# A change to a kernel

A Trainium2 kernel in Tile for eight cores. Each change is traced through the code before it is run; then its result is given, and at the end why.

## The inputs

From the reference program:

~~~python
kernel_name = 'mk_seq_postln_d2_jaxref_r8_f10104'
~~~

The reference program's inputs, by name, type and shape, before any split over the cores:

~~~text
L0_attn_hidden_states: bfloat16 [2, 1024, 256]
L0_attn_Wqkv_w: bfloat16 [4096, 256]
L0_attn_Wqkv_b: bfloat16 [4096]
L0_attn_lambda_q1: bfloat16 [128]
L0_attn_lambda_k1: bfloat16 [128]
L0_attn_lambda_q2: bfloat16 [128]
L0_attn_lambda_k2: bfloat16 [128]
L0_attn_subln_w: bfloat16 [256]
L0_attn_out_w: bfloat16 [256, 2048]
L0_attn_out_b: bfloat16 [256]
L0_ffn_W1: bfloat16 [1024, 256]
L0_ffn_W2: bfloat16 [256, 1024]
L0_ffn_W3: bfloat16 [1024, 256]
L1_attn_Wq: bfloat16 [256, 256]
L1_attn_bq: bfloat16 [256]
L1_attn_Wk: bfloat16 [256, 256]
L1_attn_bk: bfloat16 [256]
L1_attn_Wv: bfloat16 [256, 256]
L1_attn_bv: bfloat16 [256]
L1_attn_Wo: bfloat16 [256, 256]
L1_attn_bo: bfloat16 [256]
L1_ffn_w12: bfloat16 [8, 256, 256]
L1_ffn_w3: bfloat16 [8, 256, 128]
L1_ffn_router_w: bfloat16 [8, 256]
L1_ffn_expert_bias: bfloat16 [8]
L1_ffn_sw1: bfloat16 [1024, 256]
L1_ffn_sw2: bfloat16 [1024, 256]
L1_ffn_sw3: bfloat16 [256, 1024]
~~~

## The kernel

This version passes the check below. Parts that the changes do not touch are left out, as marked.

~~~python
import math
import numpy as np
import concourse.bass as bass
from concourse import mybir
from concourse.libnrt import (
    PhysicalAddress,
    get_dma_mask_from_physical,
    logical_to_physical_core_id,
)
BF = mybir.dt.bfloat16
HF = mybir.dt.float16
F32 = mybir.dt.float32
# ... lines 13 to 15 left out
POOL = mybir.EngineType.Pool
LAMBDA_INIT = 0.8 - 0.6 * math.exp(-0.3)
EPS = 1e-5
# ... lines 19 to 48 left out
def _transfer(pa, mask, sem, src, dst):
    return bass.RemoteDMATransfer(
        dma_engine_mask=mask,
        srcs=[src],
        dsts=[bass.Dst(dst, rid=pa.rid, pnc=pa.pnc, write_sem=sem)],
        alu_op=bass.HOSTGEN_ALU_COPY,
    )
def kernel(tc, ins, outs):
# ... lines 57 to 70 left out
    for hr in range(4):
# ... lines 72 to 74 left out
        for hr in range(4):
# ... lines 76 to 78 left out
    for hr in range(4):
# ... lines 80 to 82 left out
    for hr in range(4):
# ... lines 84 to 90 left out
        for ht in range(4):
# ... lines 92 to 106 left out
    with ExitStack() as es:
        wp = es.enter_context(tc.sbuf_pool(name="wp", bufs=1))
        sm = es.enter_context(tc.sbuf_pool(name="sm", bufs=3))
        wk = es.enter_context(tc.sbuf_pool(name="wk", bufs=2))
# ... lines 111 to 116 left out
        def S_tile():
            return pS.tile([128, 2, 512], F32, name="ps_s", tag="s")
        pool = {}
        def O_tile():
            return pool["o"].tile([128, 512], F32, name="ps_o", tag="o")
# ... lines 122 to 129 left out
        w1T = wp.tile([128, 2, 1024], BF, name="w1T")
        w3T = wp.tile([128, 2, 1024], BF, name="w3T")
        w2T = l0.tile([128, 8, 256], BF, name="w2T")
        sw1T = wp.tile([128, 2, 1024], BF, name="sw1T")
        sw2T = wp.tile([128, 2, 1024], BF, name="sw2T")
        sw3T = wp.tile([128, 8, 256], BF, name="sw3T")
        w12T = wp.tile([128, 2, 2048], BF, name="w12T")
# ... lines 137 to 161 left out
        ident, m0, hadt = (ct[:, 128 * i : 128 * i + 128] for i in range(3))
# ... lines 163 to 182 left out
        for f, t_, n in ((G, wqr, "Wq"), (G, wkr, "Wk"), (D, wvr, "Wv"), (D, wor, "Wo")):
            f(out=t_[:], in_=ins["L1_attn_" + n][:, :].rearrange("(a p) n -> p a n", p=128))
        bqk = wp.tile([128, 6], BF, name="bqk")
        for i, n in enumerate(("bq", "bk", "bv")):
            D(out=bqk[:, 2 * i : 2 * i + 2], in_=ins["L1_attn_" + n][:].rearrange("(a p) -> p a", p=128))
        bo = wp.tile([128, 256], BF, name="bo")
        D(out=bo[:], in_=ins["L1_attn_bo"][:].partition_broadcast(128))
        rwT = wp.tile([128, 2, 8], BF, name="rwT")
        for a in range(2):
            D(out=rwT[:, a, :], in_=ins["L1_ffn_router_w"][:, 128 * a : 128 * a + 128].rearrange("e p -> p e"))
        eb = wp.tile([128, 8], BF, name="eb")
        D(out=eb[:], in_=ins["L1_ffn_expert_bias"][:].partition_broadcast(128))
        onesf = wp.tile([128, 128], F32, name="onesf")
        nc.vector.memset(onesf[:], 1.0)
        warm = wp.tile([128, 512], BF, name="warm")
        nc.vector.memset(warm[:], 0.0)
# ... lines 199 to 213 stand in the diff
            )
            nc.vector.tensor_scalar(out=y[:].bitcast(I32), in0=y[:].bitcast(I32), scalar1=0x5F3759E0, scalar2=None, op0=ALU.add)
            for w in (v, v4):
                q = sm.tile([128, 1], F32, name="rs_q")
                nc.vector.scalar_tensor_tensor(out=q[:], in0=y[:], scalar=w[:], in1=y[:], op0=ALU.mult, op1=ALU.mult)
                z = sm.tile([128, 1], F32, name="rs_y")
# ... lines 220 to 234 stand in the diff
                nc.tensor.transpose(tp[:, e, :], src[:, 128 * e : 128 * e + 128], ident)
            nc.scalar.copy(dst, tp[:])
        vbase = (0, 672, 768, 128)
        v1p = [wp.tile([128, 4, 1408], HF, name=f"v1p{t}") for t in range(2)]
        def v_of(t, kk, h):
            g, r = divmod(h, 4)
            w0 = 160 * g + vbase[r] - 32 * r
            return v1p[t][:, kk, w0 : w0 + 128]
        for t in range(2):
            for kk in range(4):
                (nc.gpsimd if t else nc.vector).memset(v1p[t][:, kk], 0.0)
# ... lines 246 to 251 stand in the diff
        qkvbf = wp.tile([128, 6], F32, name="qkvbf")
        nc.vector.tensor_copy(qkvbf[:], qkvb[:])
        qT = [l0.tile([128, 4, 512], BF, name=f"qT{t}") for t in range(2)]
        kT = [l0.tile([128, 2, 512], BF, name=f"kT{t}") for t in range(2)]
# ... lines 256 to 258 left out
        def evac(dst, src, bcol, on_act):
            if on_act:
                nc.scalar.activation(dst, src, AF.Identity, bias=qkvbf[:, bcol : bcol + 1])
            else:
                nc.vector.tensor_scalar(out=dst, in0=src, scalar1=qkvbf[:, bcol : bcol + 1], scalar2=None, op0=ALU.add)
        def proj_k(qb):
            ps = S_tile()
            for m in range(2):
                for a in range(2):
                    nc.tensor.matmul(ps[:, m, :], lhsT=wkT[:, a, 128 * m : 128 * m + 128], rhs=xT[qb][:, a, :], start=a == 0, stop=a == 1)
            for m in range(2):
                evac(kT[qb][:, m, :], ps[:, m, :], 4 + m, False)
        def proj_q(qb, hp):
            ps = S_tile()
            for m in range(2):
                h = 2 * hp + m
                for a in range(2):
                    nc.tensor.matmul(
                        ps[:, m, :],
                        lhsT=wqT[:, a, 128 * h : 128 * h + 128],
                        rhs=xT[qb][:, a, :].rearrange("p (i j c) -> p i c j", i=4, c=4),
                        start=a == 0,
                        stop=a == 1,
# ... lines 282 to 289 stand in the diff
                    for a in range(2):
                        nc.tensor.matmul(ps[:, m, 0:256], lhsT=xT[qb][:, a, 128 * i : 128 * i + 128], rhs=wvT[:, a, :], start=a == 0, stop=a == 1)
                nc.vector.tensor_tensor(
                    out=va[qb][:, 2 * ih : 2 * ih + 2, 0:256],
                    in0=ps[:, :, 0:256],
                    in1=vb[:].unsqueeze(1).broadcast_to([128, 2, 256]),
                    op=ALU.add,
# ... lines 297 to 304 stand in the diff
                ps = S_tile()
                for m in range(2):
                    nc.tensor.matmul(
                        ps[:, m, c0:512],
                        lhsT=kT[kt // 4][:, m, 128 * (kt % 4) : 128 * (kt % 4) + 128],
                        rhs=qT[qb][:, 2 * hp + m, c0:512],
                        start=True,
                        stop=True,
                    )
                nc.scalar.activation(pt[:, :, c0:512], ps[:, :, c0:512], AF.Exp, scale=scale)
                if 128 * kt >= 512 * qb:
                    nc.vector.tensor_tensor(
                        out=pt[:, :, c0 : c0 + 128],
                        in0=pt[:, :, c0 : c0 + 128],
                        in1=m0.unsqueeze(1).broadcast_to([128, 2, 128]),
                        op=ALU.mult,
                    )
# ... lines 322 to 328 stand in the diff
                om = O_tile()
                o.append(om)
                for kt in range(i + 1):
                    nc.tensor.matmul(
                        om[:, 0:257],
                        lhsT=pts[qb, hp, kt][:, m, col : col + 128],
                        rhs=va[kt // 4][:, kt % 4, 0:257],
                        start=kt == 0,
                        stop=kt == i,
                    )
                nc.vector.reciprocal(rlall[:, i, hp, m : m + 1], om[:, 256:257])
                if m == 1:
                    t2 = sm.tile([128, 256], F32, name="t2")
# ... lines 342 to 356 stand in the diff
        snd = l0.tile([128, 8, 256], HF, name="snd")
        owT = l0.tile([128, 4, 256], HF, name="owT")
        def outproj(i):
            op = pool["x"].tile([128, 256], F32, name="op", tag="x")
# ... lines 361 to 367 stand in the diff
        cur = bA
        steps = []
        for st, h in enumerate((1, 2, 4)):
            sv = (w2T, bA, bB)[st][:].rearrange("p (n two h) d -> p n two h d", two=2, h=h)
            dv = (bA, bB, bA)[st][:].rearrange("p (n two h) d -> p n two h d", two=2, h=h)
            for n in range(8 // (2 * h)):
                for j in range(h):
                    for o_, op in ((0, ALU.add), (1, ALU.subtract)):
                        steps.append((dv[:, n, o_, j], sv[:, n, 0, j], sv[:, n, 1, j], op))
        def butterfly(n):
            for o_, a_, b_, op in steps[:n]:
                nc.gpsimd.tensor_tensor(out=o_, in0=a_, in1=b_, op=op)
            del steps[:n]
# ... lines 381 to 387 stand in the diff
            return es.enter_context(
                tc.collective(replica_groups=GROUPS, shared_outs=[r1[0][:], r1[1][:], G2[0][:], G2[1][:], ev[0][:], ev[1][:]], sems=6)
            )
        def group_send(make):
            for arm in tc.SwitchCoreId([POOL], n=128):
# ... lines 393 to 395 left out
                for pieces in make(me % 4):
                    cc.remote_dma_fused([_transfer(pa, m, sem.sem, src(r % 4), dst) for r, pa, m in tg for sem, src, dst in [pieces]])
        def send_partial(i):
            def make(me):
                yield (
                    cc.sems[i // 4],
                    lambda r: snd[32 * r : 32 * r + 32, i, :],
                    r1[i // 4][32 * (i % 4) : 32 * (i % 4) + 32, me, :],
                )
            group_send(make)
        qkb = wp.tile([128, 2, 4], F32, name="qkb")
        qcb = wp.tile([128, 4, 256], F32, name="qcb")
        wop = wp.tile([128, 4, 256], HF, name="wop")
        bvob = wp.tile([128, 256], F32, name="bvob")
        def l1_constants():
            for par in range(2):
                ps = pool["x"].tile([128, 4], F32, name="ps_b", tag="x")
                nc.tensor.matmul(ps[:], lhsT=cl[:, 128 + 128 * par : 256 + 128 * par], rhs=bqk[:, 0:4], start=True, stop=True)
                nc.vector.tensor_copy(qkb[:, :, par::2], ps[:].rearrange("p (n a) -> p n a", n=2))
                pw = O_tile()
                nc.tensor.matmul(pw[:], lhsT=cl[:, 128 + 128 * par : 256 + 128 * par], rhs=wor[:], start=True, stop=True)
                nc.vector.tensor_copy(wop[:, par::2, :], pw[:].rearrange("p (a n) -> p a n", a=2))
            nc.vector.tensor_scalar(out=qkb[:, 0, :], in0=qkb[:, 0, :], scalar1=0.25, scalar2=None, op0=ALU.mult)
            for ht in range(4):
                nc.gpsimd.tensor_scalar(out=qcb[:, ht, :], in0=cd[:, 256 * ht : 256 * ht + 256], scalar1=qkb[:, 0, ht : ht + 1], scalar2=None, op0=ALU.add)
            bvr = wp.tile([128, 2, 128], BF, name="bvr")
            nc.vector.tensor_copy(bvr[:], bqk[:, 4:6].unsqueeze(2).broadcast_to([128, 2, 128]))
            pb = pool["x"].tile([128, 256], F32, name="ps_bv", tag="x")
            for a in range(2):
                nc.tensor.matmul(pb[:], lhsT=bvr[:, a, :], rhs=wor[:, a, :], start=a == 0, stop=a == 1)
# ... lines 426 to 432 stand in the diff
        P_ = nc.gpsimd
        prep = []
        for t_, s_ in ((wqp, wqr), (wkp, wkr)):
            for a in range(2):
                prep.append((P_.memset, t_[:, a], 0.0))
                prep.append((P_.tensor_copy, t_[:, a, :, 0:16], s_[:, a, :].rearrange("p (h d) -> p h d", d=16)))
        prep.append((P_.tensor_copy, lself[:], cl[:, 0:128]))
        prep.append((P_.tensor_copy, hmf[:], cl[:, 1408:1420]))
        for t in range(2):
            prep.append((lambda o_, a_, b_: P_.tensor_tensor(out=o_, in0=a_, in1=b_, op=ALU.add), xob[:, t, :], xown[:, t, :], outb[:]))
        def l1_prep(n):
            for f, *args in prep[:n]:
                f(*args)
            del prep[:n]
        def lambdas():
            lp = wp.tile([128, 2], F32, name="lp")
            lv = lamt[:].rearrange("p (a b) -> p a b", b=2)
            nc.gpsimd.tensor_tensor(out=lp[:].unsqueeze(2), in0=lv[:, :, 0:1], in1=lv[:, :, 1:2], op=ALU.mult)
            lps = pool["x"].tile([128, 2], F32, name="lps", tag="x")
            nc.tensor.matmul(lps[:], lhsT=onesf[:], rhs=lp[:], start=True, stop=True)
            le = wp.tile([128, 2], F32, name="le")
            nc.scalar.activation(le[:], lps[:], AF.Exp)
            nc.gpsimd.tensor_scalar(out=nlam[:], in0=le[:, 0:1], scalar1=le[:, 1:2], scalar2=LAMBDA_INIT, op0=ALU.subtract, op1=ALU.add)
            subs = wp.tile([128, 2], F32, name="subs")
# ... lines 457 to 548 stand in the diff
        pool["o"] = es.enter_context(tc.psum_pool(name="pO2", bufs=2, reuse_waits="tile"))
        pool["x"] = es.enter_context(tc.psum_pool(name="pX2", bufs=2, reuse_waits="tile"))
        l1 = es.enter_context(tc.sbuf_pool(name="l1", bufs=1, reuse_waits="tile"))
# ... lines 552 to 558 stand in the diff
                        ps[:, 128 * ht : 128 * ht + 128], lhsT=wqp[:, a, 4 * ht : 4 * ht + 4, :], rhs=x2T[t][:, a, :], start=a == 0, stop=a == 1
                    )
            q2 = l1.tile([128, 4, 128], HF, name="q2", bufs=2)
            nc.vector.scalar_tensor_tensor(
                out=q2[:], in0=ps[:].rearrange("p (h j) -> p h j", h=4), scalar=0.25, in1=qcb[:, :, 128 * t : 128 * t + 128], op0=ALU.mult, op1=ALU.add
            )
            for hr in range(4):
                nc.vector.tensor_scalar(out=q2m[t][:, hr], in0=q2[:], scalar1=hmf[:, hr : hr + 1], scalar2=None, op0=ALU.mult)
        def l1_kv(t):
            G3 = l1.tile([128, 2, 512], HF, name="G3", bufs=2)
            for a in range(2):
                (nc.vector.tensor_copy if a else nc.gpsimd.tensor_copy)(
                    G3[:, a, :].rearrange("p (k r j) -> p r k j", r=4, j=32),
# ... lines 572 to 578 stand in the diff
                    out=k1[t][:, ht, :], in0=ps[:, :], scalar=qkb[:, 1, ht : ht + 1], in1=kc[:, 512 * t : 512 * t + 512], op0=ALU.add, op1=ALU.add
                )
            for kp in range(2):
                ps = S_tile()
                for j in range(2):
                    kt = 2 * kp + j
                    for a in range(2):
                        nc.tensor.matmul(ps[:, j, 0:256], lhsT=G3[:, a, 128 * kt : 128 * kt + 128], rhs=wvr[:, a, :], start=a == 0, stop=a == 1)
                for r in range(4):
                    src = ps[:, :, 0:256].rearrange("p j (g r d) -> p j g r d", r=4, d=16)[:, :, :, r, :]
                    dst = v1p[t][:, 2 * kp : 2 * kp + 2, vbase[r] : vbase[r] + 640].rearrange("p j (g w) -> p j g w", w=160)[:, :, :, 0:16]
# ... lines 590 to 596 stand in the diff
            nc.vector.tensor_tensor(out=dst, in0=dst, in1=m, op=ALU.mult)
        def l1_score(ps, t, kh, h, base):
            ht, hr = divmod(h, 4)
            for kk in range(4):
                lo = 32 * kk if kh == t else 0
                c0 = base + (starts[kk] if kh == t else 128 * kk)
                nc.tensor.matmul(
                    ps[:, c0 : c0 + 128 - lo], lhsT=k1[kh][:, ht, 128 * kk : 128 * kk + 128], rhs=q2m[t][:, hr, ht, lo:128], start=True, stop=kh != t or h >= STEEP
                )
                if kh == t and h < STEEP:
                    nc.tensor.matmul(ps[:, c0 : c0 + 32], lhsT=ident, rhs=cd[:, 1344:1376], start=False, stop=True)
        def l1_pv(ot, t, kh, h, pt, base, first, last):
            hr = h % 4
            for kk in range(4):
                lo = 32 * kk if kh == t else 0
                c0 = base + (starts[kk] if kh == t else 128 * kk)
                nc.tensor.matmul(
# ... lines 614 to 666 stand in the diff
            for a in range(2):
                nc.tensor.matmul(pl[:], lhsT=x3T[t][:, a, :], rhs=rwT[:, a, :], start=a == 0, stop=a == 1)
            sc = sm.tile([128, 8], F32, name="sc")
            nc.scalar.activation(sc[:], pl[:], AF.Tanh, scale=0.5)
            nc.vector.tensor_scalar(out=sc[:], in0=sc[:], scalar1=0.5, scalar2=0.5, op0=ALU.mult, op1=ALU.add)
            se = sm.tile([128, 8], F32, name="se")
            nc.vector.tensor_tensor(out=se[:], in0=sc[:], in1=eb[:], op=ALU.add)
            mx = sm.tile([128, 8], F32, name="mx")
            mi = sm.tile([128, 8], mybir.dt.uint32, name="mi")
            nc.vector.max_with_indices(out_max=mx[:], out_indices=mi[:], in_=se[:])
            mf = sm.tile([128, 8], F32, name="mf")
            nc.vector.tensor_copy(mf[:], mi[:])
            k0 = sm.tile([128, 8], F32, name="k0")
            nc.vector.scalar_tensor_tensor(out=k0[:], in0=hmf[:, 4:12], scalar=mf[:, 0:1], in1=sc[:], op0=ALU.is_equal, op1=ALU.mult)
            k1_ = sm.tile([128, 8], F32, name="k1_")
            nc.vector.scalar_tensor_tensor(out=k1_[:], in0=hmf[:, 4:12], scalar=mf[:, 1:2], in1=sc[:], op0=ALU.is_equal, op1=ALU.mult)
            nc.vector.tensor_tensor(out=k0[:], in0=k0[:], in1=k1_[:], op=ALU.add)
            su = sm.tile([128, 1], F32, name="su")
            nc.vector.reduce_sum(su[:], k0[:], axis=AX.X)
            nc.vector.tensor_scalar(out=su[:], in0=su[:], scalar1=1e-9, scalar2=None, op0=ALU.add)
# ... lines 687 to 737 stand in the diff
~~~

## The check

Each version is built for the chip and then run in the instruction-level simulator with its race detector on. The run must end, and the outputs must be finite and agree with the reference within bounds. A version can fail by a data race, a semaphore race, a deadlock, NaN or inf, wrong values, a read of memory that it has not written, or a refusal by the build. The simulator fills memory that was never written with NaN and refuses most reads of bytes that still belong to an earlier tile. Tile gives a tile its slot at its first write; tiles of one tag take their slots in the order in which the code first writes them, while other ready work may be reordered; a deadlock over slots is found when the kernel is built.

## Change 1, to the kernel above

~~~diff
--- before.py
+++ after.py
@@ -199,15 +199,17 @@
         wps = S_tile()
         for _ in range(9):
             nc.tensor.matmul(wps[:, 0, :], lhsT=warm[:, 0:128], rhs=warm[:], start=True, stop=True)
+        nhalf = wp.tile([128, 1], F32, name="nhalf")
+        nc.vector.memset(nhalf[:], -0.5)
         epst = wp.tile([128, 1], F32, name="epst")
         nc.vector.memset(epst[:], EPS)
         nc.scalar.preload_act_table_set("natural_log_exp_and_others")
         I32 = mybir.dt.int32
-        def rsqrt_eps(var):
+        def rsqrt_eps(var, eps, mul=1.0):
             v = sm.tile([128, 1], F32, name="rs_v")
-            nc.vector.tensor_scalar(out=v[:], in0=var, scalar1=16.0, scalar2=16.0 * EPS, op0=ALU.mult, op1=ALU.add)
+            nc.vector.tensor_scalar(out=v[:], in0=var, scalar1=16.0 * mul, scalar2=16.0 * eps, op0=ALU.mult, op1=ALU.add)
             v4 = sm.tile([128, 1], F32, name="rs_v4")
-            nc.vector.tensor_scalar(out=v4[:], in0=var, scalar1=4.0, scalar2=4.0 * EPS, op0=ALU.mult, op1=ALU.add)
+            nc.vector.tensor_scalar(out=v4[:], in0=var, scalar1=4.0 * mul, scalar2=4.0 * eps, op0=ALU.mult, op1=ALU.add)
             y = sm.tile([128, 1], F32, name="rs_y")
             nc.vector.tensor_scalar(
                 out=y[:].bitcast(I32), in0=v[:].bitcast(I32), scalar1=1, scalar2=-1, op0=ALU.logical_shift_right, op1=ALU.bitwise_xor
@@ -220,15 +222,20 @@
                 nc.vector.scalar_tensor_tensor(out=z[:], in0=q[:], scalar=3.0, in1=y[:], op0=ALU.subtract, op1=ALU.mult)
                 y = z
             return y
-        def layernorm(dst, src_ps, resid):
-            y = sm.tile([128, 256], F32, name="ln_y")
-            nc.vector.tensor_tensor(out=y[:], in0=src_ps, in1=resid, op=ALU.add)
+        def layernorm(dst, ps, mul=1.0, on_pool=True):
             st = sm.tile([128, 6], F32, name="ln_st")
-            nc.vector.bn_stats(out=st[:], in_=y[:])
+            nc.vector.bn_stats(out=st[:], in_=ps)
             mv = sm.tile([128, 2], F32, name="ln_mv")
             nc.vector.bn_aggr(out=mv[:], in_=st[:])
-            rs = rsqrt_eps(mv[:, 1:2])
-            nc.vector.tensor_scalar(out=dst, in0=y[:], scalar1=mv[:, 0:1], scalar2=rs[:], op0=ALU.subtract, op1=ALU.mult)
+            eps = EPS / mul**2
+            if on_pool:
+                v = sm.tile([128, 1], F32, name="ln_v")
+                nc.vector.tensor_scalar(out=v[:], in0=mv[:, 1:2], scalar1=eps, scalar2=None, op0=ALU.add)
+                rs = sm.tile([128, 1], F32, name="ln_rs")
+                nc.gpsimd.tensor_tensor(out=rs[:], in0=v[:], in1=nhalf[:], op=ALU.pow)
+            else:
+                rs = rsqrt_eps(mv[:, 1:2], eps)
+            nc.vector.tensor_scalar(out=dst, in0=ps, scalar1=mv[:, 0:1], scalar2=rs[:], op0=ALU.subtract, op1=ALU.mult)
         def transposed(src, dst):
             tp = pool["x"].tile([128, 2, 128], HF, name="tp", tag="x")
             for e in range(2):
@@ -246,6 +253,8 @@
             for b0 in vbase:
                 ones = v1p[t][:, :, b0 : b0 + 640].rearrange("p k (g w) -> p k g w", w=160)[:, :, :, 16:17]
                 (nc.gpsimd if t else nc.vector).memset(ones, 1.0)
+        ident2 = wp.tile([128, 128], HF, name="ident2")
+        nc.vector.tensor_scalar(out=ident2[:], in0=ident, scalar1=2.0, scalar2=None, op0=ALU.mult)
         r1 = [wp.tile([128, 4, 256], HF, name=f"r1{t}") for t in range(2)]
         G2 = [wp.tile([128, 4, 2, 128], HF, name=f"G2{t}") for t in range(2)]
         ev = [wp.tile([128, 8, 256], BF, name=f"ev{t}") for t in range(2)]
@@ -282,8 +291,8 @@
                     )
             for m in range(2):
                 evac(qT[qb][:, 2 * hp + m, :], ps[:, m, :], 2 * hp + m, m == 0)
-        def proj_v(qb):
-            for ih in range(2):
+        def proj_v(qb, ihs):
+            for ih in ihs:
                 ps = S_tile()
                 for m in range(2):
                     i = 2 * ih + m
@@ -297,8 +306,8 @@
                 )
         scale = 128**-0.5
         pts = {}
-        def scores(qb, hp):
-            for kt in range(4 * qb + 4):
+        def score(qb, hp, kts):
+            for kt in kts:
                 c0 = max(0, 128 * kt - 512 * qb)
                 pt = l0.tile([128, 2, 512], BF, name="pt", bufs=14)
                 pts[qb, hp, kt] = pt
@@ -322,7 +331,8 @@
         nlam = wp.tile([128, 1], F32, name="nlam")
         rlall = wp.tile([128, 8, 2, 2], F32, name="rlall")
         oTs = {}
-        def pv(i, hp):
+        ods, obs = {}, {}
+        def pvA(i, hp):
             qb, col = i // 4, 128 * (i % 4)
             o = []
             for m in (1, 0):
@@ -342,15 +352,24 @@
                     nc.vector.tensor_scalar(out=t2[:], in0=om[:, 0:256], scalar1=rlall[:, i, hp, 1:2], scalar2=nlam[:], op0=ALU.mult, op1=ALU.mult)
             od = sm.tile([128, 256], F32, name="od")
             nc.vector.scalar_tensor_tensor(out=od[:], in0=o[1][:, 0:256], scalar=rlall[:, i, hp, 0:1], in1=t2[:], op0=ALU.mult, op1=ALU.subtract)
+            ods[i, hp] = od
+        def pvB(i, hp):
+            od = ods.pop((i, hp))
             sq = sm.tile([128, 256], BF, name="sq")
             ss = sm.tile([128, 1], F32, name="ss")
             nc.scalar.activation(sq[:], od[:], AF.Square, accum_out=ss[:])
             rr = sm.tile([128, 1], F32, name="rr")
-            lg = sm.tile([128, 1], F32, name="lg")
-            nc.scalar.activation(lg[:], ss[:], AF.Ln, scale=1.0 / 256, bias=epst[:])
-            nc.scalar.activation(rr[:], lg[:], AF.Exp, scale=-0.5)
+            if i >= 4 and hp:
+                rr = rsqrt_eps(ss[:], EPS, 1.0 / 256)
+            else:
+                lg = sm.tile([128, 1], F32, name="lg")
+                nc.scalar.activation(lg[:], ss[:], AF.Ln, scale=1.0 / 256, bias=epst[:])
+                nc.scalar.activation(rr[:], lg[:], AF.Exp, scale=-0.5)
             ob = sm.tile([128, 256], HF, name="ob")
             nc.vector.tensor_scalar(out=ob[:], in0=od[:], scalar1=rr[:], scalar2=None, op0=ALU.mult)
+            obs[i, hp] = ob
+        def pvC(i, hp):
+            ob = obs.pop((i, hp))
             if (i, 0) not in oTs:
                 oTs[i, 0] = l0.tile([128, 4, 128], HF, name="oTs", bufs=5)
             transposed(ob, oTs[i, 0][:, 2 * hp : 2 * hp + 2, :])
@@ -361,7 +380,7 @@
             for e in range(4):
                 nc.tensor.matmul(op[:], lhsT=oTs[i, 0][:, e, :], rhs=owT[:, e, :], start=e == 0, stop=e == 3)
             nc.vector.tensor_copy(snd[:, i, :], op[:])
-        es.enter_context(tc.manual_schedule(engines={POOL}))
+        es.enter_context(tc.manual_schedule(engines={POOL, mybir.EngineType.PE, mybir.EngineType.Activation}))
         bA = l0.tile([128, 8, 256], HF, name="bA")
         bB = l0.tile([128, 8, 256], HF, name="bB")
         w2h = wp.tile([128, 8, 256], HF, name="w2h")
@@ -381,7 +400,7 @@
         def fold_w2(a):
             ps = O_tile()
             nc.tensor.matmul(ps[:], lhsT=hadt, rhs=cur[:, 2 * a : 2 * a + 2, :], start=True, stop=True)
-            nc.scalar.activation(w2h[:, 2 * a : 2 * a + 2, :], ps[:].rearrange("p (a b) -> p a b", a=2), AF.Copy, scale=1.0 / 32)
+            nc.scalar.activation(w2h[:, 2 * a : 2 * a + 2, :], ps[:].rearrange("p (a b) -> p a b", a=2), AF.Copy, scale=1.0 / 64)
         def enter():
             for n_, t_ in enumerate((xT[0], xT[1], wkT, wqT, wvT, outwT, w1T, w3T, w2T, sw1T, sw2T, sw3T, w12T, we3T)):
                 nc.gpsimd.tensor_copy(r1[0][0:1, 0, n_ : n_ + 1], t_[0:1, 0, 0:1])
@@ -426,7 +445,7 @@
             nc.vector.tensor_tensor(out=bvob[:], in0=pb[:], in1=bo[:], op=ALU.add)
         wqp = wp.tile([128, 2, 16, 32], BF, name="wqp")
         wkp = wp.tile([128, 2, 16, 32], BF, name="wkp")
-        xob = wp.tile([128, 2, 256], F32, name="xob")
+        xob = wp.tile([128, 2, 256], HF, name="xob")
         lself = wp.tile([128, 128], F32, name="lself")
         hmf = wp.tile([128, 12], F32, name="hmf")
         kc = cl[:, 384:1408]
@@ -457,92 +476,171 @@
             nc.gpsimd.tensor_scalar(out=subs[:], in0=subw[:], scalar1=1.0 - LAMBDA_INIT, scalar2=None, op0=ALU.mult)
             for c in range(4):
                 nc.gpsimd.tensor_scalar(out=owT[:, c, :], in0=outwT[:, c, :], scalar1=subs[:, c % 2 : c % 2 + 1], scalar2=None, op0=ALU.mult)
-        proj_k(0)
-        proj_q(0, 0)
-        scores(0, 0)
-        proj_v(0)
-        proj_q(0, 1)
-        scores(0, 1)
-        lambdas()
-        for i in range(4):
-            pv(i, 0)
-        proj_k(1)
-        proj_q(1, 0)
-        proj_q(1, 1)
-        proj_v(1)
-        butterfly(24)
-        l1_prep(12)
-        for i in range(4):
-            pv(i, 1)
-            outproj(i)
-        scores(1, 0)
-        for i in range(4, 8):
-            pv(i, 0)
-        cc = enter()
-        for i in range(4):
-            send_partial(i)
-        cc.wait_inc(cc.sems[0], 64, acquire=[r1[0][:]], expected_ns=3500)
-        scores(1, 1)
-        for a in range(4):
-            fold_w2(a)
-        l1_constants()
         last = {}
         x2b = [None, None]
         x2T = [None, None]
-        def ffn_round(h_out, gw, uw, xin, comb_ps=None):
+        def ffn_round(h_out, gw, uw, xin, cw=None):
             ps = S_tile()
             for n, w in ((0, gw), (1, uw)):
                 for j in range(4):
                     for a in range(2):
                         nc.tensor.matmul(ps[:, n, 128 * j : 128 * j + 128], lhsT=w(j, a), rhs=xin[:, a, :], start=a == 0, stop=a == 1)
+            th = wk.tile([128, 512], F32, name="th")
+            nc.scalar.activation(th[:], ps[:, 0, :], AF.Tanh, scale=0.5)
             sg = wk.tile([128, 512], HF, name="sg")
-            last["silu"] = nc.scalar.activation(sg[:], ps[:, 0, :], AF.Silu).ins
-            if comb_ps is not None:
-                nc.vector.tensor_tensor(out=sg[:], in0=comb_ps[:], in1=sg[:], op=ALU.mult)
+            nc.vector.scalar_tensor_tensor(out=sg[:], in0=th[:], scalar=1.0, in1=ps[:, 0, :], op0=ALU.add, op1=ALU.mult)
+            if cw is not None:
+                nc.vector.tensor_tensor(out=sg[:], in0=sg[:], in1=cw, op=ALU.mult)
             nc.vector.tensor_tensor(out=h_out.rearrange("p j t -> p (j t)"), in0=ps[:, 1, :], in1=sg[:], op=ALU.mult)
-        def ffn0(t):
+        x1, x1T, hT, x2 = {}, {}, {}, {}
+        def ffn0_norm(t):
             ps = pool["x"].tile([128, 256], F32, name="ps_r", tag="x")
+            nc.tensor.matmul(ps[:], lhsT=ident, rhs=xob[:, t, :], start=True, stop=False)
             for s in range(4):
-                nc.tensor.matmul(ps[:], lhsT=ident, rhs=r1[t][:, s, :], start=s == 0, stop=s == 3)
-            x1 = wk.tile([128, 256], HF, name="x1")
-            layernorm(x1[:], ps[:], xob[:, t, :])
-            x1T = wk.tile([128, 2, 128], HF, name="x1T")
-            transposed(x1, x1T[:])
-            hT = wk.tile([128, 8, 128], HF, name="hT")
-            for k in range(2):
-                ffn_round(
-                    hT[:, 4 * k : 4 * k + 4, :],
-                    lambda j, a: w1T[:, a, 512 * k + 128 * j : 512 * k + 128 * j + 128],
-                    lambda j, a: w3T[:, a, 512 * k + 128 * j : 512 * k + 128 * j + 128],
-                    x1T,
-                )
+                nc.tensor.matmul(ps[:], lhsT=ident, rhs=r1[t][:, s, :], start=False, stop=s == 3)
+            x1[t] = wk.tile([128, 256], HF, name="x1")
+            layernorm(x1[t][:], ps[:], on_pool=t == 1)
+        def ffn0_turn(t):
+            x1T[t] = wk.tile([128, 2, 128], HF, name="x1T")
+            transposed(x1[t], x1T[t][:])
+            hT[t] = wk.tile([128, 8, 128], HF, name="hT")
+        def ffn0_round(t, k):
+            ffn_round(
+                hT[t][:, 4 * k : 4 * k + 4, :],
+                lambda j, a: w1T[:, a, 512 * k + 128 * j : 512 * k + 128 * j + 128],
+                lambda j, a: w3T[:, a, 512 * k + 128 * j : 512 * k + 128 * j + 128],
+                x1T[t],
+            )
+        def ffn0_down(t):
             ps = pool["x"].tile([128, 256], F32, name="ps_r", tag="x")
+            nc.tensor.matmul(ps[:], lhsT=ident, rhs=x1[t][:], start=True, stop=False)
             for j in range(8):
-                nc.tensor.matmul(ps[:], lhsT=hT[:, j, :], rhs=w2h[:, j, :], start=j == 0, stop=j == 7)
-            x2 = wk.tile([128, 256], HF, name="x2")
-            layernorm(x2[:], ps[:], x1[:])
+                nc.tensor.matmul(ps[:], lhsT=hT[t][:, j, :], rhs=w2h[:, j, :], start=False, stop=j == 7)
+            x2[t] = wk.tile([128, 256], HF, name="x2")
+            layernorm(x2[t][:], ps[:], on_pool=t == 1)
+        def ffn0_x2T(t):
             x2T[t] = wp.tile([128, 2, 128], HF, name=f"x2T{t}")
-            transposed(x2, x2T[t][:])
-            return x2
+            transposed(x2[t], x2T[t][:])
         def share(t):
-            x2b[t] = wp.tile([128, 256], F32, name=f"x2b{t}")
+            x2b[t] = wp.tile([128, 256], HF, name=f"x2b{t}")
             nc.gpsimd.tensor_tensor(out=x2b[t][:], in0=x2[t][:], in1=bvob[:], op=ALU.add)
             def make(me):
                 yield (cc.sems[2 + t], lambda r: x2T[t][:], G2[t][:, me, :, :])
             group_send(make)
             cc.wait_inc(cc.sems[2 + t], 16, acquire=[G2[t][:]], expected_ns=3500)
-        x2 = [None, None]
-        pv(4, 1)
+        proj_k(0)
+        proj_q(0, 0)
+        score(0, 0, [0])
+        proj_q(0, 1)
+        score(0, 0, [1])
+        proj_v(0, [0])
+        score(0, 0, [2])
+        proj_v(0, [1])
+        score(0, 0, [3])
+        score(0, 1, [0])
+        lambdas()
+        pvA(0, 0)
+        score(0, 1, [1])
+        pvA(1, 0)
+        score(0, 1, [2])
+        pvB(0, 0)
+        pvA(2, 0)
+        score(0, 1, [3])
+        pvC(0, 0)
+        pvB(1, 0)
+        pvA(3, 0)
+        proj_k(1)
+        pvC(1, 0)
+        pvB(2, 0)
+        pvA(0, 1)
+        proj_q(1, 0)
+        pvC(2, 0)
+        pvB(3, 0)
+        pvA(1, 1)
+        score(1, 0, [0])
+        pvC(3, 0)
+        pvB(0, 1)
+        proj_v(1, [0])
+        pvA(2, 1)
+        score(1, 0, [1])
+        pvC(0, 1)
+        pvB(1, 1)
+        proj_v(1, [1])
+        pvA(3, 1)
+        score(1, 0, [2])
+        outproj(0)
+        pvC(1, 1)
+        pvB(2, 1)
+        score(1, 0, [3])
+        outproj(1)
+        pvC(2, 1)
+        pvB(3, 1)
+        score(1, 0, [4])
+        proj_q(1, 1)
+        outproj(2)
+        pvC(3, 1)
+        pvA(4, 0)
+        score(1, 0, [5])
+        outproj(3)
+        l1_prep(12)
+        cc = enter()
+        for i in range(4):
+            send_partial(i)
+        cc.wait_inc(cc.sems[0], 64, acquire=[r1[0][:]])
+        butterfly(24)
+        score(1, 0, [6])
+        pvB(4, 0)
+        pvA(5, 0)
+        score(1, 0, [7])
+        score(1, 1, [0])
+        pvC(4, 0)
+        pvB(5, 0)
+        pvA(6, 0)
+        score(1, 1, [1])
+        score(1, 1, [2])
+        pvC(5, 0)
+        pvB(6, 0)
+        pvA(7, 0)
+        score(1, 1, [3])
+        score(1, 1, [4])
+        pvC(6, 0)
+        pvB(7, 0)
+        pvA(4, 1)
+        score(1, 1, [5])
+        pvC(7, 0)
+        pvA(5, 1)
+        score(1, 1, [6])
+        pvB(4, 1)
+        ffn0_norm(0)
+        score(1, 1, [7])
+        pvC(4, 1)
+        pvB(5, 1)
+        pvA(6, 1)
+        fold_w2(0)
+        fold_w2(1)
         outproj(4)
-        pv(5, 1)
+        send_partial(4)
+        pvC(5, 1)
+        pvB(6, 1)
+        ffn0_turn(0)
+        pvA(7, 1)
+        fold_w2(2)
+        fold_w2(3)
         outproj(5)
-        x2[0] = ffn0(0)
-        for i in range(4, 8):
-            if i > 5:
-                pv(i, 1)
-                outproj(i)
-            send_partial(i)
-        cc.wait_inc(cc.sems[1], 64, acquire=[r1[1][:]], expected_ns=3500)
+        send_partial(5)
+        pvC(6, 1)
+        pvB(7, 1)
+        ffn0_round(0, 0)
+        outproj(6)
+        send_partial(6)
+        pvC(7, 1)
+        ffn0_round(0, 1)
+        outproj(7)
+        send_partial(7)
+        cc.wait_inc(cc.sems[1], 64, acquire=[r1[1][:]])
+        ffn0_down(0)
+        l1_constants()
+        ffn0_x2T(0)
         share(0)
         l0_psum.close()
         l0_stack.close()
@@ -552,7 +650,7 @@
         q2m = [l1.tile([128, 4, 4, 128], HF, name=f"q2m{t}") for t in range(2)]
         k1 = [l1.tile([128, 4, 512], HF, name=f"k1{t}") for t in range(2)]
         def l1_q(t):
-            ps = O_tile()
+            ps = pool["x"].tile([128, 512], F32, name="ps_q", tag="x")
             for ht in range(4):
                 for a in range(2):
                     nc.tensor.matmul(
@@ -572,7 +670,7 @@
                     G2[t][:, :, a, :].rearrange("p r (k j) -> p r k j", j=32),
                 )
             for ht in range(4):
-                ps = O_tile() if ht % 2 else S_tile()[:, 0, :]
+                ps = S_tile()[:, 0, :]
                 for a in range(2):
                     nc.tensor.matmul(ps[:, :], lhsT=wkp[:, a, 4 * ht : 4 * ht + 4, :], rhs=G3[:, a, :], start=a == 0, stop=a == 1)
                 nc.vector.scalar_tensor_tensor(
@@ -590,7 +688,7 @@
                     nc.scalar.copy(dst, src)
         starts = (0, 128, 224, 288)
         mk1 = cd[:, 1024:1344]
-        onT = [l1.tile([128, 4, 128], HF, name=f"onT{t}") for t in range(2)]
+        onT = [[l1.tile([128, 2, 128], HF, name=f"onT{t}{g}") for g in range(2)] for t in range(2)]
         rcall = [l1.tile([128, 4, 128], F32, name=f"rcall{t}") for t in range(2)]
         def masked(dst, n):
             m = mk1 if n == 1 else mk1.unsqueeze(1).broadcast_to([128, n, 320])
@@ -614,53 +712,53 @@
                     ot[:, lo:128],
                     lhsT=v_of(kh, kk, h),
                     rhs=pt[:, c0 : c0 + 128 - lo],
-                    start=first and hr == 0 and kk == 0,
+                    start=False,
                     stop=last and hr == 3 and kk == 3,
                     skip_group_check=True,
                 )
-        def l1_norm(ot, t, ht):
-            osb = l1.tile([128, 128], F32, name="osb", bufs=2)
-            nc.scalar.copy(osb[:], ot[:, 0:128])
-            pl = pool["x"].tile([128, 128], F32, name="ps_l", tag="x")
+        def l1_norm(ot, t, g):
+            osb = l1.tile([128, 256], F32, name="osb", bufs=2)
+            nc.scalar.copy(osb[:], ot[:, 0:256])
+            pl = pool["x"].tile([128, 256], F32, name="ps_l", tag="x")
             nc.tensor.matmul(pl[:], lhsT=lself[:], rhs=osb[:], start=True, stop=True)
-            nc.vector.reciprocal(rcall[t][:, ht, :], pl[:])
-            nc.vector.tensor_tensor(out=onT[t][:, ht, :], in0=osb[:], in1=rcall[t][:, ht, :], op=ALU.mult)
-        def attend0():
-            for ht in range(4):
-                ot = O_tile()
-                for hh in range(2):
-                    h0 = 4 * ht + 2 * hh
-                    ps = S_tile()
-                    for n in range(2):
-                        l1_score(ps[:, n, :], 0, 0, h0 + n, 0)
-                    pt = l1.tile([128, 2, 320], BF, name="p10", bufs=3)
-                    nc.scalar.activation(pt[:], ps[:, :, 0:320], AF.Exp)
-                    masked(pt[:], 2)
-                    for n in range(2):
-                        l1_pv(ot, 0, 0, h0 + n, pt[:, n, :], 0, True, True)
-                l1_norm(ot, 0, ht)
-        def attend1():
-            for ht in range(4):
-                ot = O_tile()
-                for hr in range(4):
-                    h = 4 * ht + hr
-                    ps = S_tile()
-                    l1_score(ps[:, 0, :], 1, 0, h, 0)
-                    l1_score(ps[:, 1, :], 1, 1, h, 0)
-                    pt = l1.tile([128, 832], BF, name="p11", bufs=3)
-                    last["exp"] = nc.scalar.activation(pt[:], ps[:].rearrange("p n c -> p (n c)")[:, 0:832], AF.Exp).ins
-                    masked(pt[:, 512:832], 1)
-                    l1_pv(ot, 1, 0, h, pt, 0, True, False)
-                    l1_pv(ot, 1, 1, h, pt, 512, False, True)
-                l1_norm(ot, 1, ht)
+            rc = rcall[t][:, 2 * g : 2 * g + 2, :].rearrange("p h j -> p (h j)")
+            nc.vector.reciprocal(rc, pl[:])
+            nc.vector.tensor_tensor(out=onT[t][g][:].rearrange("p h j -> p (h j)"), in0=osb[:], in1=rc, op=ALU.mult)
+        def attend(t, kh, ots, first, last, pairs=range(8)):
+            w = 320 if kh == t else 512
+            def weigh(hh, pt):
+                g, ht = hh // 4, hh // 2
+                for n in range(2):
+                    l1_pv(ots[g][:, 128 * (ht % 2) : 128 * (ht % 2) + 128], t, kh, 2 * hh + n, pt[:, n, :], 0, first, last)
+                if last and hh % 4 == 3:
+                    l1_norm(ots[g], t, g)
+            prev = None
+            for hh in pairs:
+                g, ht = hh // 4, hh // 2
+                if first and hh % 4 == 0:
+                    ots.append(O_tile())
+                    nc.tensor.matmul(ots[g][:, 0:256], lhsT=warm[:, 0:128], rhs=warm[:, 0:256], start=True, stop=False, skip_group_check=True)
+                ps = S_tile()
+                for n in range(2):
+                    l1_score(ps[:, n, :], t, kh, 2 * hh + n, 0)
+                pt = l1.tile([128, 2, 512], BF, name="p1", bufs=4)
+                nc.scalar.activation(pt[:, :, 0:w], ps[:, :, 0:w], AF.Exp)
+                if kh == t:
+                    masked(pt[:, :, 0:320], 2)
+                if prev:
+                    weigh(*prev)
+                prev = (hh, pt)
+            weigh(*prev)
         x3 = [l1.tile([128, 256], HF, name=f"x3{t}") for t in range(2)]
         x3T = [l1.tile([128, 2, 128], HF, name=f"x3T{t}") for t in range(2)]
         cb = [l1.tile([128, 8], HF, name=f"cb{t}") for t in range(2)]
         def l1_out(t):
             ps = pool["x"].tile([128, 256], F32, name="ps_r", tag="x")
+            nc.tensor.matmul(ps[:], lhsT=ident, rhs=x2b[t][:], start=True, stop=False)
             for ht in range(4):
-                nc.tensor.matmul(ps[:], lhsT=onT[t][:, ht, :], rhs=wop[:, ht, :], start=ht == 0, stop=ht == 3)
-            layernorm(x3[t][:], ps[:], x2b[t][:])
+                nc.tensor.matmul(ps[:], lhsT=onT[t][ht // 2][:, ht % 2, :], rhs=wop[:, ht, :], start=False, stop=ht == 3)
+            layernorm(x3[t][:], ps[:])
+        def l1_turn(t):
             transposed(x3[t], x3T[t][:])
         def router(t):
             pl = pool["x"].tile([128, 8], F32, name="ps_rt", tag="x")
@@ -687,51 +785,73 @@
             nc.vector.reciprocal(su[:], su[:])
             nc.vector.tensor_scalar(out=cb[t][:], in0=k0[:], scalar1=su[:], scalar2=None, op0=ALU.mult)
         h1 = [l1.tile([128, 16, 128], HF, name=f"h1{t}") for t in range(2)]
-        def ffn1(t):
-            for k in range(2):
-                ffn_round(
-                    h1[t][:, 4 * k : 4 * k + 4, :],
-                    lambda j, a: sw1T[:, a, 512 * k + 128 * j : 512 * k + 128 * j + 128],
-                    lambda j, a: sw2T[:, a, 512 * k + 128 * j : 512 * k + 128 * j + 128],
-                    x3T[t],
-                )
-            cbb = l1.tile([128, 8, 128], HF, name="cbb", bufs=2)
-            nc.gpsimd.tensor_copy(cbb[:], cb[t][:].unsqueeze(2).broadcast_to([128, 8, 128]))
-            for k in range(2):
-                cps = O_tile()
-                for j in range(4):
-                    nc.tensor.matmul(cps[:, 128 * j : 128 * j + 128], lhsT=cbb[:, 4 * k + j, :], rhs=ident, start=True, stop=True)
-                ffn_round(
-                    h1[t][:, 8 + 4 * k : 12 + 4 * k, :],
-                    lambda j, a: w12T[:, a, 1024 * k + 256 * j : 1024 * k + 256 * j + 128],
-                    lambda j, a: w12T[:, a, 1024 * k + 256 * j + 128 : 1024 * k + 256 * j + 256],
-                    x3T[t],
-                    cps,
-                )
+        def ffn1_shared(t, k):
+            ffn_round(
+                h1[t][:, 4 * k : 4 * k + 4, :],
+                lambda j, a: sw1T[:, a, 512 * k + 128 * j : 512 * k + 128 * j + 128],
+                lambda j, a: sw2T[:, a, 512 * k + 128 * j : 512 * k + 128 * j + 128],
+                x3T[t],
+            )
+        cbb = {}
+        def ffn1_routed(t, k):
+            if k == 0:
+                cbb[t] = l1.tile([128, 8, 128], HF, name="cbb", bufs=2)
+                nc.gpsimd.tensor_copy(cbb[t][:], cb[t][:].unsqueeze(2).broadcast_to([128, 8, 128]))
+            cps = O_tile()
+            for j in range(4):
+                nc.tensor.matmul(cps[:, 128 * j : 128 * j + 128], lhsT=cbb[t][:, 4 * k + j, :], rhs=ident, start=True, stop=True)
+            cws = l1.tile([128, 512], HF, name="cws", bufs=2)
+            nc.scalar.copy(cws[:], cps[:])
+            ffn_round(
+                h1[t][:, 8 + 4 * k : 12 + 4 * k, :],
+                lambda j, a: w12T[:, a, 1024 * k + 256 * j : 1024 * k + 256 * j + 128],
+                lambda j, a: w12T[:, a, 1024 * k + 256 * j + 128 : 1024 * k + 256 * j + 256],
+                x3T[t],
+                cws[:],
+            )
+        def ffn1_down(t):
             py = O_tile()
+            nc.tensor.matmul(py[:, 0:256], lhsT=ident2[:], rhs=x3[t][:], start=True, stop=False)
             for j in range(16):
                 rhs = sw3T[:, j, :] if j < 8 else we3T[:, 0, 256 * (j - 8) : 256 * (j - 8) + 256]
-                nc.tensor.matmul(py[:, 0:256], lhsT=h1[t][:, j, :], rhs=rhs, start=j == 0, stop=j == 15)
+                nc.tensor.matmul(py[:, 0:256], lhsT=h1[t][:, j, :], rhs=rhs, start=False, stop=j == 15)
             fin = wp.tile([128, 256], BF, name=f"fin{t}")
-            layernorm(fin[:], py[:, 0:256], x3[t][:])
+            layernorm(fin[:], py[:, 0:256], mul=0.5)
             inc = cc.remote_dma_broadcast_einops(ev[t][:], fin[:], remote_sem=cc.sems[4 + t], repeat="R p d -> S p R d")
             cc.wait_inc(cc.sems[4 + t], inc, acquire=[ev[t][:]])
             for b in range(2):
                 ovw = out[b, 512 * t : 512 * t + 512, :].rearrange("(j c) d -> j (c d)", c=4)
                 nc.sync.dma_start(out=ovw, in_=ev[t][:, 4 * b : 4 * b + 4, :].rearrange("j c d -> j (c d)"))
+        ot0, ot1 = [], []
+        ffn0_norm(1)
         l1_q(0)
-        x2[1] = ffn0(1)
+        ffn0_turn(1)
+        l1_kv(0)
+        ffn0_round(1, 0)
+        ffn0_round(1, 1)
+        attend(0, 0, ot0, True, True, range(0, 4))
+        ffn0_down(1)
+        attend(0, 0, ot0, True, True, range(4, 8))
+        ffn0_x2T(1)
         share(1)
-        l1_kv(0)
-        with tc.issue_after(last["silu"]):
-            attend0()
+        l1_q(1)
+        attend(1, 0, ot1, True, False, range(0, 4))
         l1_out(0)
+        attend(1, 0, ot1, True, False, range(4, 8))
+        l1_turn(0)
+        l1_kv(1)
         router(0)
-        l1_q(1)
-        l1_kv(1)
-        attend1()
-        with tc.issue_after(last["exp"]):
-            l1_out(1)
-            router(1)
-            ffn1(0)
-            ffn1(1)
+        attend(1, 1, ot1, False, True)
+        ffn1_shared(0, 0)
+        l1_out(1)
+        ffn1_shared(0, 1)
+        ffn1_routed(0, 0)
+        l1_turn(1)
+        router(1)
+        ffn1_routed(0, 1)
+        ffn1_shared(1, 0)
+        ffn1_down(0)
+        ffn1_shared(1, 1)
+        ffn1_routed(1, 0)
+        ffn1_routed(1, 1)
+        ffn1_down(1)
~~~

### Trace

1. Hunks in order.
- Lines 199–222: adds `nhalf`. `rsqrt_eps` gains `eps` and `mul`. `layernorm` reads PSUM directly and takes its root on Pool (`ALU.pow`) or DVE.
- Line 246: adds `ident2` = 2·`ident`.
- Lines 282–361: `proj_v`, `scores` and `pv` are split into pieces, with `ods`/`obs` carried between them (`sm`, 3 slots).
- Line 361: the manual schedule now also covers PE and Activation.
- Lines 381, 426: the fold scale becomes 1/64 and `xob` becomes HF.
- Line 457: the main program is interleaved anew. Silu becomes Tanh, and the residual goes through PE.
- Lines 552–666: `l1_q` moves to tag "x", `l1_kv` uses only `S_tile`, and attention runs in pairs with a zeroing matmul. `onT` is split and `rcall` is written two heads groups at a time.
- Lines 687 on: `ffn1` is split, `cws` is added, `ident2` carries the residual, and the tail order is new.

2. Is the doubled activation cancelled everywhere? `th` = tanh(x/2) and `sg` = (th+1)·x = 2·silu(x). In layer 0, `hT` is doubled and `w2h` is scaled 1/64 instead of 1/32, so the product is unchanged, and `x1` enters with weight 1 through `ident`. In layer 1 both shared and routed `h1` are doubled, and `ident2` doubles `x3`. `layernorm(..., mul=0.5)` uses eps = EPS/0.25 = 4·EPS. Variance 4s + 4·EPS gives half the root, times twice the difference. Exact.

3. Root: the else branch passes `mul`=1. In `pvB`, `rsqrt_eps(ss, EPS, 1.0/256)` gives 16·(ss/256+EPS) and 4·(…), matching the old form. The unwritten `rr` tile in that branch is rebound before any read, so nothing touches it. On Pool, `v` and `nhalf` are F32 [128,1] in SBUF, and `nhalf` is memset before use. The Trainium skill forbids Pool only PSUM operands here; `v` was evacuated by DVE. It does not say whether Pool takes `pow`.

4. PSUM operand count. `scalar_tensor_tensor(in0=th, in1=ps[:,0,:])` has one PSUM tensor. The next multiply reads `ps[:,1,:]` with SBUF `sg`. `cps` is first copied to `cws`. `layernorm` reads one PSUM tensor, plus [P,1] scalars from SBUF. The limit of one PSUM tensor input to VectorE is kept.

5. Score slots: `pt` has 14. (0,0) takes 1–4, (0,1) takes 5–8, and (1,0) takes 9–16. Allocation 15 at `score(1,0,[6])` needs (0,0,0), last read by `pvA(3,0)`, long before. Allocation 23, `score(1,1,[6])`, needs the ninth tile, (1,0,0), last read by `pvA(7,0)`, which stands before `score(1,1,[3])`. Allocation 24 needs (1,0,1), with the same last reader. PE in code order cannot wait on a later PE instruction here.

6. Sources before reads. `pvA(0,0)` follows `score(0,0,[0])` and `lambdas()`, which writes `nlam`. `pvA(4,0)` needs kt 0..4 and `va[1]` half 0: `score(1,0,[4])` and `proj_v(1,[0])` precede. `pvA(6,0)` needs kt 6 and `proj_v(1,[1])`: both precede. `pvA(4,1)` follows `score(1,1,[4])`, 5 follows [5], 6 follows [6], and 7 follows [7]. `proj_q(1,1)` precedes `score(1,1,[0])`. No missing writer.

7. Carried tiles: at most two `od` are open (after `pvA(4,1)` and `pvA(5,1)`), against three slots. `ob` opens in `pvB` and closes in the matching `pvC` before the third. `oTs` has 5 slots: 0..3 open first, and `outproj(0..3)` all precede `pvC(4,0)`. Enough.

8. Pool order: `enter()`, sends 0–3, the wait for 64 on `sems[0]`, then `butterfly(24)`. Can that wait hold up its own producers? `snd` 0–3 come from `outproj(0..3)`, all before `enter()`, and no peer send 0–3 needs a butterfly. The steps number 8 per stage, 24 in all, and leave the result in `bA`, which is `cur`. `fold_w2` waits for Pool, then `outproj(4)` feeds send 4, so the chain only goes forward. `sems[1]` is waited on after sends 4–7. `expected_ns` is dropped, as it was already absent in the `ev` wait.

9. Was ordering lost with `issue_after`? It ordered instruction issue on engines only; data edges stay tracked by tile. `enter()` now reads `w2T` before the butterfly, and the butterfly only reads `w2T`.

10. `l1_prep(12)` runs 8+2+2 = 12 entries before `ffn0_norm(0)` reads `xob`. `l1_constants` writes `bvob`, `qcb` and `wop` before `share(0)`, `l1_q(0)` and `l1_out(0)` respectively.

11. New accumulation: `matmul(ots[g][:, 0:256], warm, warm, start=True)` writes zeros and sets the bits over columns 0–255. Every `l1_pv` then has `start=False` into columns 128·(ht%2)+lo. A start flag clears the whole bank's bits on the 32-partition quadrants its matmul writes, here all 128 partitions, and here only one is issued per bank, before all heads. Heads of pair hh=0 go to ht 0, hh=3 to ht 1, and hh=4 to g=1, column 0. `warm` is memset to 0.0.

12. "o" slots, 2: `ot0[0]` closes with the `osb` copy at hh=3, `ot0[1]` at hh=7, then `ot1[0]` and `ot1[1]` stay open from `attend(1,0)` to `attend(1,1)`. Does anything ask for a third meanwhile? Between them run `l1_out(0)` ("x"), `l1_turn` ("x"), `l1_kv(1)` (`S_tile` now, not `O_tile`) and `router` ("x"). `ffn1_routed(0,0)` comes after both norms. No cycle.

13. Pair scores: for kh==t the widths are 128+96+64+32 = 320, all read by Exp; for the cross block they are 4·128 = 512. The PV reads the same columns. `p1` has 4 slots with two live. `pl` [128,256] F32 is 1 KiB, and `ps_q` is 2 KiB, exactly one bank.

14. Tail: `ffn0_norm(1)` reads `r1[1]` after its acquire. `wk` gives two `x1`, `x1T`, `hT` and `x2`, one per t. `share(1)` follows `ffn0_x2T(1)`, and `l1_q(1)` follows it. Pool reaches the `pow` of `ffn0_down(1)` before the `sems[3]` wait, so `x2[1]` does not depend on that wait.

15. Space: `th` adds 4096 B and `cws` 2048; `osb` adds 1024. `ln_y` drops 3072, `xob` and `x2b` drop 2048, and the score tiles drop 640. Growth is under 2 KiB, and the total cannot be formed from the printed lines.

16. Weighing: no printed line gives a fault. The riskiest new access is the head accumulation without a start flag, closed by the `warm` matmul with `start=True`. The in-order PE is closed by the slot counts of steps 5, 7 and 12. Residual doubts are Pool `pow` and space. The forecast is that the version should pass.

Verdict before the run: it passes the check (chance of passing: 77 in 100).

### Result

The version passed the check.

## Why change 1 passed

A near version read memory that it had not written, or went out of bounds:

~~~text
concourse.bass_interp.WorkerFailure: Worker process crashed during simulation: 1 (exit code 1), 2 (exit code 1), 3 (exit code 1), 4 (exit code 1), 5 (exit code 1), 6 (exit code 1), 7 (exit code 1), 8 (exit code 1)
Worker 1 raised RuntimeError: Attempt to read data for sbuf tensor nlam_243 (id: 57) accessed memory that's uninitialized
(The other workers' errors are in this exception's `raised`, and on stderr.)
~~~

From that version to this one:

~~~diff
--- before.py
+++ after.py
@@ -539,8 +539,8 @@
         score(0, 0, [3])
         score(0, 1, [0])
+        lambdas()
         pvA(0, 0)
         score(0, 1, [1])
         pvA(1, 0)
-        lambdas()
         score(0, 1, [2])
         pvB(0, 0)
~~~

`nlam` is one tile in `wp`, declared in the hunk that introduces `pvA`. `pvA` reads it when `m == 1`, as `scalar2=nlam[:]` in the `t2` instruction on the Vector engine. Its only printed writer is the Pool `tensor_scalar(out=nlam[:], ...)` inside `lambdas()`.

The new main program interleaves these calls by hand, so a read could easily precede the write. What keeps it right is `lambdas()` standing directly before `pvA(0, 0)`, the first reader. Tile then records a read after a write and generates the wait between Pool and the Vector engine.

The near version moves only that call, to after `pvA(1, 0)`. The readers in `pvA(0, 0)` and `pvA(1, 0)` are traced before any write of `nlam`. They have no producer to wait for, and the later write can only be ordered behind them. The message names `nlam_243` as uninitialized. It does not name the instruction; likely it is the `t2` instruction of `pvA(0, 0)`.

The rule comes from the code order, from Tile's tracking of dependencies through access history, and from the message: a read waits only for writes traced before it. The kernel before the change also called `lambdas()` ahead of its first `pv`.

On a chip. No chip run of this version is shown, and a pass in the simulator leaves that open.

The trace in hindsight. Step 6 decided it: "`pvA(0,0)` follows `score(0,0,[0])` and `lambdas()`, which writes `nlam`".

Step 8 is false where it lists "the wait for 64 on `sems[0]`" in Pool's order. This `cc.wait_inc` executes nothing and holds no engine; later accesses of `r1[0]` on this core wait for the count.

Step 14 is false in "Pool reaches the `pow` of `ffn0_down(1)` before the `sems[3]` wait". Pool never runs that wait; it holds later accesses of `G2[1]`.

The other counts hold: 14 score slots, 24 butterfly steps, 12 prep entries, 320 columns. The result settles, for the build and simulator, the doubts over Pool `pow` and space.

Step 15 could not total space because allocations are left out.

To carry over. When a hand-written interleaving replaces a block order, find for each shared constant tile the first call that reads it and check that the call writing it is traced earlier. Tile will not make a read wait for a write that the code issues later.
